# A change to a kernel

A Trainium2 kernel in raw Bass. Each change is traced through the code before it is run; then its result is given, and at the end why.

## The inputs

From the reference program:

~~~python
kernel_name = 'mk_lm_tower_d4_tok_ids512_r4_46eee4'
~~~

The reference program's inputs, by name, type and shape:

~~~text
x: int32 [2, 1024]
L0_tok_feature_table: float32 [121, 37]
L0_tok_special_embed: float32 [4, 128]
L0_tok_W1: float32 [37, 64]
L0_tok_b1: float32 [64]
L0_tok_W2: float32 [64, 128]
L0_tok_b2: float32 [128]
L0_attn_Wq: float32 [128, 128]
L0_attn_bq: float32 [128]
L0_attn_Wk: float32 [128, 128]
L0_attn_bk: float32 [128]
L0_attn_Wv: float32 [128, 128]
L0_attn_bv: float32 [128]
L0_ffn_fc1_w: float32 [512, 128]
L0_ffn_fc1_b: float32 [512]
L0_ffn_fc2_w: float32 [64, 512]
L0_ffn_fc2_b: float32 [64]
L1_attn_w_attn: float32 [128, 1544]
L1_attn_w_proj: float32 [512, 128]
L1_ffn_ln_g: float32 [128]
L1_ffn_ln_b: float32 [128]
L1_ffn_w_r: float32 [8, 128]
L1_ffn_b_r: float32 [8]
L1_ffn_W1: float32 [8, 128, 512]
L1_ffn_b1: float32 [8, 512]
L1_ffn_W2: float32 [8, 512, 128]
L1_ffn_b2: float32 [8, 128]
L2_attn_w_qkv: float32 [384, 128]
L2_attn_w_proj: float32 [128, 128]
L2_attn_b_proj: float32 [128]
L2_ffn_pos_w: float32 [128, 1, 3]
L2_ffn_pos_b: float32 [128]
L2_ffn_qkv_w: float32 [384, 128]
L2_ffn_qkv_b: float32 [384]
L2_ffn_wo_w: float32 [128, 128]
L2_ffn_wo_b: float32 [128]
L3_attn_Lambda_re: float32 [64]
L3_attn_Lambda_im: float32 [64]
L3_attn_B: float32 [64, 128, 2]
L3_attn_C: float32 [128, 64, 2]
L3_attn_D: float32 [128]
L3_attn_log_step: float32 [64]
L3_ffn_gate_w: float32 [128, 16]
L3_ffn_gate_b: float32 [16]
L3_ffn_shared_w1: float32 [128, 192]
L3_ffn_shared_b1: float32 [192]
L3_ffn_shared_w2: float32 [96, 128]
L3_ffn_shared_b2: float32 [128]
L3_ffn_shared_act: float32 [5]
L3_ffn_expert_w1: float32 [16, 128, 192]
L3_ffn_expert_b1: float32 [16, 192]
L3_ffn_expert_w2: float32 [16, 96, 128]
L3_ffn_expert_b2: float32 [16, 128]
L3_ffn_expert_act: float32 [16, 5]
~~~

## The kernel

This version passes the check below. Parts that the changes do not touch are left out, as marked.

~~~python
from contextlib import ExitStack
import numpy as np
import concourse.bass as bass
from concourse import mybir
F32 = mybir.dt.float32
I32 = mybir.dt.int32
ACT = mybir.ActivationFunctionType
ALU = mybir.AluOpType
AX = mybir.AxisListType
P = 128
D = 128
B = 2
S = 1024
N = B * S
TILES = N // P
CH = S // P
VOC = 121
EPS = 1e-5
BANK = 512
# ... lines 20 to 30 left out
class Core:
    pass
# ... lines 33 to 36 left out
RET_H, RET_D = 8, 64
CONST_COLS = {"ident": 128, "interp": 128, "pairmean": 128, "one": 128, "sel8": 8 * 128, "ropecos": S, "ropesin": S,
              "expand": 256, "pid": 1, "quarter": 4, "lower8": 64, "lower16": 256}
def constants():
    out = {}
    out["ident"] = np.eye(P, dtype=np.float32)
    half, pos = D // 2, np.linspace(0.0, 1.0, D, dtype=np.float32) * np.float32(D // 2 - 1)
# ... lines 44 to 49 left out
    pair = np.arange(D) // 2
# ... lines 51 to 69 left out
def layernorm(nc, m, name, src, dst, dstT, gain=None, shift=None):
    with ExitStack() as ctx:
# ... lines 72 to 75 left out
        chain, var_ready, pool_step, normed, turned = (sem(x) for x in ("chain", "var_ready", "pool_step", "normed", "turned"))
# ... lines 77 to 121 left out
def load_stage(nc, m, w):
    with ExitStack() as ctx:
# ... lines 124 to 136 left out
        turned, copied = sem("w_turned"), sem("w_copied")
# ... lines 138 to 191 left out
def stage_l0_tables(nc, m, w):
    with ExitStack() as ctx:
        def sb(name, shape, dt=F32):
            return ctx.enter_context(nc.sbuf_tensor(f"l0_{name}", shape, dt))
# ... lines 196 to 199 left out
        qT, kT, v = sb("qT", [P, VOC]), sb("kT", [P, VOC]), sb("v", [VOC, D + 1])
# ... lines 201 to 212 left out
        ps_s = ctx.enter_context(nc.psum_tensor("l0_ps_s", [P, BANK], F32))
# ... lines 214 to 290 left out
        def _(dve):
            steps = [0]
# ... lines 293 to 336 left out
def stage_l0_ffn(nc, m, w):
    NP = N // 2
    with ExitStack() as ctx:
        def sb(name, shape, dt=F32):
            return ctx.enter_context(nc.sbuf_tensor(f"l0f_{name}", shape, dt))
# ... lines 342 to 346 left out
        ps_s = ctx.enter_context(nc.psum_tensor("l0f_ps_s", [P, 2, BANK], F32))
        ps_h = ctx.enter_context(nc.psum_tensor("l0f_ps_h", [P, 2, BANK], F32))
        ps_c = ctx.enter_context(nc.psum_tensor("l0f_ps_c", [P, 2, BANK], F32))
        ps_o = ctx.enter_context(nc.psum_tensor("l0f_ps_o", [P, 2, BANK], F32))
        pairs_summed, pairs_copied = sem("pairs_summed"), sem("pairs_copied")
        hid_ready, hid_done, out_ready, out_done, dup = (sem(x) for x in ("hid_ready", "hid_done", "out_ready", "out_done", "dup"))
# ... lines 353 to 388 left out
        def _(act):
# ... lines 390 to 392 left out
            for i in range(8):
                b, c = i // 4, i % 4
                act.wait_ge(hid_ready, i + 1)
                act.activation(hid[:, c, b * BANK:(b + 1) * BANK], ps_h[:, i % 2, :], ACT.Gelu,
                               bias=m.fc1_b[:, c:c + 1]).then_inc(hid_done, 1)
# ... lines 398 to 416 left out
        def sb(name, shape, dt=F32):
            return ctx.enter_context(nc.sbuf_tensor(f"l1_{name}", shape, dt))
# ... lines 419 to 428 left out
def l1_gates(nc, m, r):
    with ExitStack() as ctx:
        def sb(name, shape, dt=F32):
            return ctx.enter_context(nc.sbuf_tensor(f"l1g_{name}", shape, dt))
# ... lines 433 to 490 left out
        def _(dve):
            steps = [0]
# ... lines 493 to 509 left out
            for b in range(B):
                lg = ps_g[0:RET_H, 2 * b:2 * b + 2, :].rearrange("p g n -> p (g n)")
                to = r.LT[0:RET_H, b * S:(b + 1) * S]
# ... lines 513 to 529 left out
def l1_heads(nc, m, r):
# ... lines 531 to 534 left out
    with ExitStack() as ctx:
        def sb(name, shape, dt=F32):
            return ctx.enter_context(nc.sbuf_tensor(f"l1h_{name}", shape, dt))
# ... lines 538 to 573 left out
        def _(pe):
# ... lines 575 to 578 left out
            with pe.Fori(0, B) as b:
                def rope(hp, n):
                    job, kind, half = 4 * hp + n, n // 2, n % 2
# ... lines 582 to 659 left out
        def _(dve):
            for signal in (a_used, b_used, k_ready, *wide_free, y_used, diag_ready):
                dve.sem_inc(signal, FROM)
            with dve.Fori(0, B) as b:
                def rope(hp, n):
                    job, half = 4 * hp + n, n % 2
# ... lines 666 to 681 left out
                def gap(h, _):
# ... lines 683 to 690 left out
                    dve.sem_inc(wide_free[job % 2], 1)
                def off(h, j):
# ... lines 693 to 697 left out
                    dve.tensor_tensor(sq[:, h % 2, OFF[j]:OFF[j] + width].rearrange("p (i t) -> p i t", t=P),
                                      wide[:, job % 2, 0:width].rearrange("p (i t) -> p i t", t=P),
                                      r.keyfade[:, bass.ds(b, 1), j, j + 1:CH, h].rearrange("p a i -> p (a i)").unsqueeze(2)
                                      .broadcast_to([P, CH - 1 - j, P]), ALU.mult).then_inc(scaled, 1)
                    dve.wait_ge(scaled, b * 7 * RET_H + 7 * h + j + 1)
                    dve.sem_inc(wide_free[job % 2], 1)
# ... lines 704 to 742 left out
        def _(act):
            with act.Fori(0, B) as b:
# ... lines 745 to 747 left out
                def diag(h, _):
# ... lines 749 to 753 left out
                    act.sem_inc(wide_free[job % 2], 1)
# ... lines 755 to 762 left out
                for g in range(CH // 2):
# ... lines 764 to 766 left out
                    act.activation(yT[:, g % 2, :, :].rearrange("p e n -> p (e n)"), wide[:, job % 2, :], ACT.Copy).then_inc(yT_ready, 1)
                    act.wait_ge(yT_ready, b * 4 + g + 1)
                    act.sem_inc(wide_free[job % 2], 1)
        @block.gpsimd
        def _(pool):
# ... lines 772 to 774 left out
            pool.sem_inc(q_ready, FROM)
# ... lines 776 to 795 left out
def router(nc, m, r, name, E, wrT, lower, extra):
    G = E + extra
    with ExitStack() as ctx:
        def sb(x, shape, dt=F32):
            return ctx.enter_context(nc.sbuf_tensor(f"{name}_{x}", shape, dt))
# ... lines 801 to 807 left out
        logits, exps, dve_step, turned, copied, biased, bias_used, b2_in = (
            sem(k) for k in ("logits", "exps", "dve_step", "turned", "copied", "biased", "bias_used", "b2_in"))
# ... lines 810 to 816 left out
        def _(pe):
# ... lines 818 to 822 left out
            ins.then_inc(logits, 1)
            pe.wait_ge(dve_step, 12)
            for t in range(TILES):
                ins = pe.transpose(ps_g[0:G, t // 4, (t % 4) * P:(t % 4 + 1) * P], r.gates[:, t, :], m.ident)
                if t % 4 == 3:
                    ins.then_inc(turned, 1)
# ... lines 829 to 838 left out
        def _(act):
            act.wait_ge(dve_step, 4)
            act.activation(r.gates[:, :, 0:E], lg[:, :, :], ACT.Exp).then_inc(exps, 1)
            for g in range(4):
                act.wait_ge(turned, g + 1)
                act.activation(gT[:, g * BANK:(g + 1) * BANK], ps_g[0:G, g, :], ACT.Copy).then_inc(copied, 1)
        @block.vector
        def _(dve):
            steps = [0]
            def link(ins):
                steps[0] += 1
                ins.then_inc(dve_step, 1)
                dve.wait_ge(dve_step, steps[0])
# ... lines 852 to 855 left out
            dve.wait_ge(logits, 1)
# ... lines 857 to 879 left out
def l1_experts(nc, m, r):
    E, UNITS = 8, 8
    with ExitStack() as ctx:
        def sb(name, shape, dt=F32):
            return ctx.enter_context(nc.sbuf_tensor(f"l1e_{name}", shape, dt))
# ... lines 885 to 894 left out
        def _(sp):
            with sp.Fori(0, E // 2) as it:
                for k in range(2):
                    e = it * 2 + k
                    sp.wait_ge(down_ready, FROM + it * UNITS)
                    sp.dma_start(w1[:, k, :], r.W1_dram[bass.ds(e, 1), :, :].rearrange("e p f -> p (e f)")).then_inc(slot_in[k], 16)
                    sp.dma_start(w2[:, k, :, :], r.W2_dram[bass.ds(e, 1), :, :].rearrange("e (c p) d -> p (e c) d", p=P)).then_inc(slot_in[k], 16)
# ... lines 902 to 904 left out
        def _(pe):
            pe.sem_inc(down_ready, FROM)
# ... lines 907 to 930 left out
        def _(act):
            act.sem_inc(hid_ready, FROM)
            act.activation(prime[:, :], m.pid, ACT.Gelu)
            with act.Fori(0, E // 2) as it:
                for u in range(UNITS):
                    act.wait_ge(down_ready, FROM + it * UNITS + max(u - 1, 0))
                    for c in range(4):
                        act.wait_ge(up_ready, it * 32 + 4 * u + c + 1)
                        act.activation(hid[:, u % 2, c, :], ps_u[:, c, :], ACT.Gelu, bias=b1[:, u // 4, c:c + 1]).then_inc(hid_ready, 1)
        @block.vector
        def _(dve):
            dve.sem_inc(down_used, FROM)
# ... lines 943 to 954 left out
        def sb(name, shape, dt=F32):
            return ctx.enter_context(nc.sbuf_tensor(f"l1f_{name}", shape, dt))
# ... lines 957 to 980 left out
def stage_l2_attn(nc, m, w):
    H, HW, ROLL, WIN = 8, 16, 32, 64
    with ExitStack() as ctx:
        def sb(name, shape, dt=F32):
            return ctx.enter_context(nc.sbuf_tensor(f"l2_{name}", shape, dt))
# ... lines 986 to 1001 left out
        oT = sb("oT", [P, S])
# ... lines 1003 to 1005 left out
        ps_t = ctx.enter_context(nc.psum_tensor("l2_ps_t", [P, BANK], F32))
        ps_g = ps_q[:, :, 0:2 * P].rearrange("p q (a n) -> p q a n", a=2)
        ps_o = ctx.enter_context(nc.psum_tensor("l2_ps_o", [P, BANK], F32))
        qkv_ready, qkv_in, qk_ready = (sem(x) for x in ("qkv_ready", "qkv_in", "qk_ready"))
        dve_step, exps, o_ready, o_turned, oT_in, moved, yT_in, out_ready, out_used = (
            sem(x) for x in ("dve_step", "exps", "o_ready", "o_turned", "oT_in", "moved", "yT_in", "out_ready", "out_used"))
# ... lines 1012 to 1014 left out
        def _(pe):
            pe.wait_ge(const_in, 32)
            for signal in (moved, out_ready, o_turned):
                pe.sem_inc(signal, FROM)
            for b in range(B):
                for g in range(2 * b, 2 * b + 2):
# ... lines 1021 to 1028 left out
                    pe.wait_ge(o_ready, FROM + g + 1)
                    if g >= 1:
                        pe.wait_ge(oT_in, g)
                    for t in range(4):
                        ins = pe.transpose(ps_t[:, t * P:(t + 1) * P], o[:, t, :], m.ident)
                    ins.then_inc(o_turned, 1)
                pe.wait_ge(oT_in, 2 * b + 2)
# ... lines 1036 to 1042 left out
                for g in range(2 * b, 2 * b + 2):
                    if g >= 1:
                        pe.wait_ge(out_used, g)
# ... lines 1046 to 1049 left out
                    ins.then_inc(out_ready, 1)
        @block.scalar
        def _(act):
            act.activation(prime[:, :], m.pid, ACT.Exp, scale=-1.0)
            with act.Fori(0, B) as b:
                for half in range(2):
                    g = b * 2 + half
                    act.wait_ge(qkv_ready, g + 1)
                    act.wait_ge(o_ready, FROM + g)
                    act.activation(qkv[:, :, :], ps_q[:, :, 0:3 * D], ACT.Copy).then_inc(qkv_in, 1)
                    act.wait_ge(dve_step, FROM + g * STEPS + 6)
                    act.activation(e[:, :, :, :], s[:, :, :, :], ACT.Exp, scale=float(HW) ** -0.5).then_inc(exps, 1)
                    act.wait_ge(o_turned, FROM + g + 1)
                    act.wait_ge(moved, FROM + b)
                    if half == 0:
                        act.activation(oT[:, S - ROLL:S], ps_t[:, 0:ROLL], ACT.Copy)
                        act.activation(oT[:, 0:BANK - ROLL], ps_t[:, ROLL:BANK], ACT.Copy).then_inc(oT_in, 1)
                    else:
                        act.activation(oT[:, BANK - ROLL:S - ROLL], ps_t[:, :], ACT.Copy).then_inc(oT_in, 1)
                act.wait_ge(moved, FROM + b + 1)
                act.wait_ge(out_ready, FROM + b * 2)
                of = ps_g.rearrange("p q a (k r) -> p q a k r", r=8)
                to = yT[:, ROLL:ROLL + S].rearrange("p (k h r) -> p k h r", h=H, r=8)
                for h in range(H):
                    act.activation(to[:, 0:15, h, :], of[:, h // 2, h % 2, 0:15, :], ACT.Copy)
                for half in range(2):
                    place = (to[:, 15, 0:4, :] if half == 0 else yT[:, 0:ROLL].rearrange("p (h r) -> p h r", r=8))
# ... lines 1077 to 1079 left out
        def _(pool):
            with pool.Fori(0, 2 * B) as g:
                pool.wait_ge(qkv_in, g + 1)
                for t in range(4):
                    pool.wait_ge(dve_step, FROM + g * STEPS + max(t - 1, 0))
                    q = qkv[:, t, 0:D].rearrange("p (h d) -> p h d", h=H).unsqueeze(2).broadcast_to([P, H, H, HW])
                    k = qkv[:, t, D:2 * D].rearrange("p (h d) -> p h d", h=H).unsqueeze(1).broadcast_to([P, H, H, HW])
                    pool.tensor_tensor(qk[:, t % 2, :, :, :], q, k, ALU.mult).then_inc(qk_ready, 1)
        @block.vector
        def _(dve):
            for signal in (o_ready, dve_step):
                dve.sem_inc(signal, FROM)
            with dve.Fori(0, B) as b:
                for half in range(2):
                    g = b * 2 + half
                    steps = [0]
                    def link(ins):
                        steps[0] += 1
                        ins.then_inc(dve_step, 1)
                        dve.wait_ge(dve_step, FROM + g * STEPS + steps[0])
# ... lines 1100 to 1104 left out
                    wide_mx = mx1.unsqueeze(2).broadcast_to([P, 4 * H, H])
# ... lines 1106 to 1111 left out
                    dve.wait_ge(o_turned, FROM + g)
                    for t in range(4):
                        a = e[:, t, :, :].unsqueeze(2).broadcast_to([P, H, HW, H])
                        v = qkv[:, t, 2 * D:3 * D].rearrange("p (g d) -> p d g", g=H).unsqueeze(1).broadcast_to([P, H, HW, H])
                        link(dve.tensor_tensor(av[:, t % 2, :, :, :], a, v, ALU.mult))
                        link(dve.tensor_reduce(o[:, t, :], av[:, t % 2, :, :, :].rearrange("p h d g -> p (h d) g"), AX.X, ALU.add))
                    dve.sem_inc(o_ready, 1)
                for half in range(2):
                    g = b * 2 + half
                    dve.wait_ge(out_ready, FROM + g + 1)
                    hh = m.h[:, bass.ds(g * 4, 4), :]
                    dve.tensor_tensor(hh, hh, ps_o[:, :].rearrange("p (t d) -> p t d", t=4), ALU.add).then_inc(out_used, 1)
TOPK = 16
TH, TW = 8, 16
def stage_l2_ffn(nc, m, w):
    layernorm(nc, m, "ln_l2f", m.h, m.xn, m.xnT)
    with ExitStack() as ctx:
        def sb(name, shape, dt=F32):
            return ctx.enter_context(nc.sbuf_tensor(f"t_{name}", shape, dt))
        r = Core()
        r.xc = sb("xc", [P, N])
        r.v = sb("v", [P, TILES, TH, TW + 1])
        r.wpad = sb("wpad", [P, 2, 2, P])
        r.bpad = sb("bpad", [P, 2, 2])
        r.wo_b = sb("wo_b", [1, D])
        topk_prepare(nc, m, r, w)
        topk_attend(nc, m, r)
def topk_prepare(nc, m, r, w):
    with ExitStack() as ctx:
        def sb(name, shape, dt=F32):
            return ctx.enter_context(nc.sbuf_tensor(f"tp_{name}", shape, dt))
# ... lines 1143 to 1151 left out
        def _(sp):
# ... lines 1153 to 1155 left out
            sp.dma_start(r.wo_b[:, :], row(w["L2_ffn_wo_b"])).then_inc(loaded, 16)
            sp.wait_ge(loaded, 64)
        @block.gpsimd
        def _(pool):
            pool.memset(r.v[:, :, :, TW:TW + 1], 1.0)
            pool.memset(r.wpad[:, :, :, :], 0.0).then_inc(pool_step, 1)
# ... lines 1162 to 1164 left out
            for kind in range(2):
                pool.tensor_copy(r.wpad[:, kind, :, :].rearrange("p g (h x) -> p (g h) x", x=32)[:, :, 0:TW],
                                 m.wqkv3[:, kind, :].rearrange("p (gh d) -> p gh d", d=TW)).then_inc(pool_step, 1)
                pool.tensor_copy(brow[:, kind, :, :].rearrange("p g (h x) -> p (g h) x", x=32)[:, :, 0:TW],
                                 qkvb[:, kind * D:(kind + 1) * D].rearrange("p (gh d) -> p gh d", d=TW)).then_inc(pool_step, 1)
        @block.tensor
        def _(pe):
            pe.wait_ge(pool_step, 6)
            for n in range(4):
                ins = pe.matmul(ps_b[:, n:n + 1], brow[0:1, n // 2, n % 2, :], m.one[0:1, 0:1], start=True, stop=True)
            ins.then_inc(b_ready, 1)
            pe.wait_ge(dve_step, 6)
            for t in range(TILES):
                if t >= 2:
                    pe.wait_ge(v_done, t - 1)
                pe.matmul(ps_v[:, t % 2, 0:D], r.xc[:, t * P:(t + 1) * P], m.wqkv3[:, 2, :], start=True, stop=False)
                pe.matmul(ps_v[:, t % 2, 0:D], m.one[0:1, :], qkvb[:, 2 * D:3 * D], start=False, stop=True).then_inc(v_ready, 1)
        @block.scalar
        def _(act):
            for t in range(TILES):
                act.wait_ge(v_ready, t + 1)
                act.activation(r.v[:, t, :, 0:TW], ps_v[:, t % 2, 0:D].rearrange("p (h d) -> p h d", h=TH), ACT.Copy).then_inc(v_done, 1)
        @block.vector
        def _(dve):
            steps = [0]
            def link(ins):
                steps[0] += 1
                ins.then_inc(dve_step, 1)
                dve.wait_ge(dve_step, steps[0])
            dve.wait_ge(loaded, 64)
            mid = posw[:, 1:2]
            link(dve.tensor_scalar(mid, mid, 1.0, None, ALU.add))
            link(dve.tensor_scalar(r.xc[:, :], m.xnT[:, :], mid, posb[:, 0:1], ALU.mult, ALU.add))
            for b in range(B):
                a, z = b * S, (b + 1) * S
                link(dve.scalar_tensor_tensor(r.xc[:, a + 1:z], m.xnT[:, a:z - 1], posw[:, 0:1], r.xc[:, a + 1:z], ALU.mult, ALU.add))
                link(dve.scalar_tensor_tensor(r.xc[:, a:z - 1], m.xnT[:, a + 1:z], posw[:, 2:3], r.xc[:, a:z - 1], ALU.mult, ALU.add))
            dve.wait_ge(b_ready, 1)
            dve.tensor_copy(r.bpad[:, :, :].rearrange("p a b -> p (a b)"), ps_b[:, 0:4])
def topk_attend(nc, m, r):
    SC = float(D) ** -0.5
    PAIR, FIRST, AHEAD = 2 * TH, 8, 3
    KEPT = 4
    nc.disable_value_cache = True
    with ExitStack() as ctx:
# ... lines 1210 to 1216 stand in the diff
        left = sb("left", [P, 4, S])
        ex = sb("ex", [P, 4, S])
        exT = sb("exT", [P, 2, CH, P])
        acc = sb("acc", [P, 2, P])
        rden, o, oT = sb("rden", [P, TH]), sb("o", [P, D]), sb("oT", [P, D])
        prime = sb("prime", [P, 1])
        ps_s = ctx.enter_context(nc.psum_tensor("ta_ps_s", [P, 2, S], F32))
        ps_t = ctx.enter_context(nc.psum_tensor("ta_ps_t", [P, S], F32))
        ps_o = ctx.enter_context(nc.psum_tensor("ta_ps_o", [P, BANK], F32))
        ps_p = ctx.enter_context(nc.psum_tensor("ta_ps_p", [P, BANK], F32))
        proj_ready, proj_done, q_in, v_in = sem("proj_ready"), sem("proj_done"), sem("q_in"), sem("v_in")
        max_done = [sem("first_max"), sem("second_max")]
        s_ready, s_free, first_out, left_ready, left_exp, kept, turned, exT_in = (
            sem(x) for x in ("s_ready", "s_free", "first_out", "left_ready", "left_exp", "kept", "turned", "exT_in"))
        acc_out, acc_turned = sem("acc_out"), sem("acc_turned")
# ... lines 1232 to 1407 stand in the diff
                    dve.wait_ge(rden_ready, tile + 1)
# ... lines 1409 to 1424 stand in the diff
        def sb(name, shape, dt=F32):
            return ctx.enter_context(nc.sbuf_tensor(f"l3_{name}", shape, dt))
        r = Core()
        r.B, r.C, r.D = sb("B", [ST, D, 2]), sb("C", [P, ST, 2]), sb("D", [P, 1])
        r.par = sb("par", [P, 3])
        r.w1, r.w2, r.v1, r.v2, r.dd = (sb(x, [P, P]) for x in ("w1", "w2", "v1", "v2", "dd"))
        r.cos, r.sin, r.fade = sb("cos", [P, S]), sb("sin", [P, S]), sb("fade", [P, 1])
        r.par_in = signals(nc, m, "l3_")("par_in")
        with nc.Block() as block:
            @block.sync
            def _(sp):
                for half in range(2):
                    for i, name in enumerate(("Lambda_re", "Lambda_im", "log_step")):
                        sp.dma_start(r.par[half * ST:(half + 1) * ST, i:i + 1], col(w["L3_attn_" + name]),
                                     allow_slow_non_contiguous=True).then_inc(r.par_in, 16)
                sp.dma_start(r.B[:, :, :], w["L3_attn_B"]).then_inc(r.par_in, 16)
                sp.dma_start(r.C[:, :, :], w["L3_attn_C"]).then_inc(r.par_in, 16)
                sp.dma_start(r.D[:, :], col(w["L3_attn_D"]), allow_slow_non_contiguous=True).then_inc(r.par_in, 16)
        r.n_par = 9 * 16
        layernorm(nc, m, "ln_l3a", m.h, m.xn, m.xnT)
        ssm_prepare(nc, m, r, ST)
        ssm_run(nc, m, r)
def ssm_prepare(nc, m, r, ST):
    with ExitStack() as ctx:
        def sb(name, shape, dt=F32):
            return ctx.enter_context(nc.sbuf_tensor(f"l3p_{name}", shape, dt))
        small = sb("small", [P, 32])
        names = ("step angle turns r half sh sr c s a b den t1 t2 gr gi magr pc ps").split()
        v = {name: small[:, i:i + 1] for i, name in enumerate(names)}
        power = sb("power", [P, 2, 12])
        tmp = sb("tmp", [P, 2, S // 2])
        bbar = sb("bbar", [ST, 2, D])
        tb = sb("tb", [ST, 2, D])
        x1, x2 = sb("x1", [P, 2, ST]), sb("x2", [P, 2, ST])
        ps_b = ctx.enter_context(nc.psum_tensor("l3p_ps_b", [P, BANK], F32))
        ps_c = ctx.enter_context(nc.psum_tensor("l3p_ps_c", [P, BANK], F32))
        sem = signals(nc, m, "l3p_")
        dve_step, act_step, outs, turned, x_ready = (sem(k) for k in ("dve_step", "act_step", "outs", "turned", "x_ready"))
        TWO_PI = 2.0 * np.pi
        TWO_PI_HI = 6.28125
        ROUND = 12582912.0
        PI_BELOW = 3.1415925
        block = ctx.enter_context(nc.Block())
        @block.scalar
        def _(act):
            act.wait_ge(r.par_in, r.n_par)
            act.activation(v["step"], r.par[:, 2:3], ACT.Exp).then_inc(act_step, 1)
            act.wait_ge(act_step, 1)
            act.activation(r.fade[:, :], r.par[:, 0:1], ACT.Exp, scale=v["step"]).then_inc(act_step, 1)
            act.wait_ge(dve_step, 7)
            act.activation(v["sr"], v["r"], ACT.Sin).then_inc(act_step, 1)
            act.activation(v["sh"], v["half"], ACT.Sin).then_inc(act_step, 1)
            act.wait_ge(turned, 1)
            act.activation(r.w1[:, :], ps_b[:, 0:P], ACT.Copy)
            act.activation(r.w2[:, 0:ST], ps_b[:, ST:2 * ST], ACT.Copy)
            act.activation(r.w2[:, ST:P], ps_b[:, 0:ST], ACT.Copy, scale=-1.0)
            act.activation(r.v1[:, :], ps_c[:, 0:P], ACT.Copy)
            act.activation(r.v2[:, :], ps_c[:, P:2 * P], ACT.Copy)
        @block.gpsimd
        def _(pool):
# ... lines 1485 to 1489 left out
            pool.tensor_scalar(r.dd[:, :], m.ident, r.D[:, 0:1], None, ALU.mult).then_inc(x_ready, 1)
        @block.tensor
        def _(pe):
            pe.wait_ge(x_ready, 1)
            pe.transpose(ps_c[:, 0:P], x1[:, :, :].rearrange("p a s -> p (a s)"), m.ident)
            pe.transpose(ps_c[:, P:2 * P], x2[:, :, :].rearrange("p a s -> p (a s)"), m.ident)
            pe.wait_ge(outs, 1)
            pe.transpose(ps_b[:, 0:ST], bbar[:, 0, :], m.ident[0:ST, 0:ST])
            pe.transpose(ps_b[:, ST:P], bbar[:, 1, :], m.ident[0:ST, 0:ST]).then_inc(turned, 1)
        @block.vector
        def _(dve):
            steps = [0]
            def link(ins):
                steps[0] += 1
                ins.then_inc(dve_step, 1)
                dve.wait_ge(dve_step, steps[0])
            re, im = r.par[:, 0:1], r.par[:, 1:2]
            dve.wait_ge(act_step, 1)
            link(dve.tensor_tensor(v["angle"], im, v["step"], ALU.mult))
# ... lines 1509 to 1513 left out
            link(dve.tensor_scalar(v["half"], v["r"], 0.5, None, ALU.mult))
# ... lines 1515 to 1547 left out
def ssm_run(nc, m, r):
    JOBS = N // BANK
    with ExitStack() as ctx:
        def sb(name, shape, dt=F32):
            return ctx.enter_context(nc.sbuf_tensor(f"l3r_{name}", shape, dt))
# ... lines 1553 to 1557 left out
        ps_o = ctx.enter_context(nc.psum_tensor("l3r_ps_o", [P, 2, BANK], F32))
        bu_ready, bu_used, z_ready, y_ready, u_ready, v_ready, out_ready, out_used = (
            sem(k) for k in ("bu_ready", "bu_used", "z_ready", "y_ready", "u_ready", "v_ready", "out_ready", "out_used"))
        block = ctx.enter_context(nc.Block())
        @block.tensor
        def _(pe):
# ... lines 1564 to 1569 left out
            for j in range(JOBS):
# ... lines 1571 to 1574 left out
                if j >= 2:
                    pe.wait_ge(out_used, j - 1)
# ... lines 1577 to 1581 left out
                ins.then_inc(out_ready, 1)
        @block.vector
        def _(dve):
            def add(j):
                dve.wait_ge(out_ready, j + 1)
                hh = m.h[:, 4 * j:4 * j + 4, :]
                dve.tensor_tensor(hh, hh, ps_o[:, j % 2, :].rearrange("p (t d) -> p t d", t=4), ALU.add).then_inc(out_used, 1)
            for j in range(JOBS):
# ... lines 1590 to 1600 left out
                if j >= 2:
                    dve.wait_ge(out_ready, j - 1)
# ... lines 1603 to 1607 left out
        def _(pool):
            for j in range(JOBS):
                k, c = j % 2, slice((j % 2) * BANK, (j % 2 + 1) * BANK)
                pool.wait_ge(y_ready, j + 1)
                if j >= 2:
                    pool.wait_ge(out_ready, j - 1)
                pool.tensor_tensor(v[:, k, :], y[:, j, :], r.sin[:, c], ALU.mult).then_inc(v_ready, 1)
L3_E, L3_I = 16, 96
def stage_l3_ffn(nc, m, w):
    G = L3_E + 1
    with ExitStack() as ctx:
        def sb(name, shape, dt=F32):
            return ctx.enter_context(nc.sbuf_tensor(f"l3f_{name}", shape, dt))
# ... lines 1621 to 1630 left out
        with nc.Block() as block:
            @block.sync
            def _(sp):
                sp.dma_start(r.gate_w[:, :], w["L3_ffn_gate_w"]).then_inc(r.s_router, 16)
                sp.dma_start(r.b_r[:, :], row(w["L3_ffn_gate_b"])).then_inc(r.s_router, 16)
                sp.dma_start(r.raw_act[:, 0:L3_E, :], w["L3_ffn_expert_act"].rearrange("(o e) a -> o e a", o=1)
                             .broadcast_to([P, L3_E, 5])).then_inc(r.s_par, 16)
                sp.dma_start(r.raw_act[:, L3_E, :], row(w["L3_ffn_shared_act"]).broadcast_to([P, 5])).then_inc(r.s_par, 16)
# ... lines 1639 to 1644 left out
def l3_expert_scalars(nc, m, r):
    G = L3_E + 1
    with ExitStack() as ctx:
        size, ex = (ctx.enter_context(nc.sbuf_tensor(f"l3s_{x}", [P, G, 2], F32)) for x in ("size", "ex"))
        ps = ctx.enter_context(nc.psum_tensor("l3s_ps", [P, BANK], F32))
        sem = signals(nc, m, "l3s_")
        turned, dve_step, act_step = (sem(x) for x in ("turned", "dve_step", "act_step"))
        block = ctx.enter_context(nc.Block())
        @block.tensor
        def _(pe):
# ... lines 1655 to 1658 left out
            ins.then_inc(turned, 1)
        @block.scalar
        def _(act):
            act.wait_ge(dve_step, 1)
            act.activation(ex[:, :, :], size[:, :, :], ACT.Exp, scale=-1.0).then_inc(act_step, 1)
            act.wait_ge(dve_step, 2)
            act.activation(ex[:, :, :], ex[:, :, :], ACT.Ln).then_inc(act_step, 1)
        @block.vector
        def _(dve):
            steps = [0]
            def link(ins):
                steps[0] += 1
                ins.then_inc(dve_step, 1)
                dve.wait_ge(dve_step, steps[0])
# ... lines 1673 to 1679 left out
            dve.wait_ge(turned, 1)
# ... lines 1681 to 1688 left out
def l3_experts(nc, m, r, w):
    G, GROUPS = L3_E + 1, 4
    UNITS = 2 * GROUPS
    LOOPS = L3_E // 2
    with ExitStack() as ctx:
        def sb(name, shape, dt=F32):
            return ctx.enter_context(nc.sbuf_tensor(f"l3e_{name}", shape, dt))
# ... lines 1696 to 1726 left out
        def _(pe):
# ... lines 1728 to 1746 left out
            for signal in (u_ready, down_ready):
                pe.sem_inc(signal, FROM)
# ... lines 1749 to 1758 left out
        def _(act):
            def unit(it, u):
# ... lines 1761 to 1763 left out
                if g == 0:
                    act.activation(limit[:, (u // GROUPS) % 2, :], r.u_limit[:, bass.ds(e, 1), :].rearrange("p a k -> p (a k)"),
                                   ACT.Copy).then_inc(limit_in, 1)
                act.activation(up_[:, g, :], ps_u[0:L3_I, u % 2, :], ACT.Identity, bias=r.u_bias[:, bass.ds(e, 1)]).then_inc(u_out, 1)
                act.wait_ge(g_clipped, n + 1)
                act.nop(nofuse=True)
                act.activation(sig[:, g, :], gate[:, g, :], ACT.Sigmoid, bias=r.ag_bias[:, bass.ds(e, 1)],
                               scale=r.raw_act[0:L3_I, bass.ds(e, 1), 0]).then_inc(sig_ready, 1)
# ... lines 1772 to 1793 left out
        def _(dve):
# ... lines 1795 to 1817 left out
            dve.sem_inc(down_free, 2)
# ... lines 1819 to 1833 left out
def tower_memory(nc, m, ctx):
    def sb(name, shape, dt=F32):
        return ctx.enter_context(nc.sbuf_tensor(name, shape, dt))
    m.consts = sb("consts", [P, sum(CONST_COLS.values())])
    at, part = 0, {}
# ... lines 1839 to 1841 left out
    m.ident, m.interp, m.pairmean, m.one, m.sel8 = (part[x] for x in ("ident", "interp", "pairmean", "one", "sel8"))
# ... lines 1843 to 1848 left out
    m.wqkv2, m.wproj2, m.wqkv3, m.wo = sb("wqkv2", [P, 3, D]), sb("wproj2", [P, D]), sb("wqkv3", [P, 3, D]), sb("wo", [P, D])
# ... lines 1850 to 1854 left out
    def sb(name, shape, dt=F32):
        return ctx.enter_context(nc.sbuf_tensor(name, shape, dt))
# ... lines 1857 to 1902 left out
~~~

## The check

Each version is built for the chip and then run in the instruction-level simulator with its race detector on. The run must end, and the outputs must be finite and agree with the reference within bounds. A version can fail by a data race, a semaphore race, a deadlock, NaN or inf, wrong values, a read of memory that it has not written, or a refusal by the build. The simulator fills memory that was never written with NaN and refuses most reads of bytes that still belong to an earlier tile.

## Change 1, to the kernel above

~~~diff
--- before.py
+++ after.py
@@ -1210,7 +1210,7 @@
         def sb(name, shape, dt=F32):
             return ctx.enter_context(nc.sbuf_tensor(f"ta_{name}", shape, dt))
         sem = signals(nc, m, "ta_")
-        qT, kT = sb("qT", [P, 2, S]), sb("kT", [P, 2, S])
+        qT, kT = sb("qT", [P, 2, N]), sb("kT", [P, 2, N])
         vseq = sb("vseq", [P, CH, TH, 2 * TW])
         qz = sb("qz", [P, 2, TH, P])
         top, ntop = sb("top", [P, 2, 2, 8]), sb("ntop", [P, 4])
@@ -1232,176 +1232,178 @@
         values_done, rden_ready, o_ready, o_turned, oT_in, out_ready, out_used = (
             sem(x) for x in ("values_done", "rden_ready", "o_ready", "o_turned", "oT_in", "out_ready", "out_used"))
         block = ctx.enter_context(nc.Block())
-        PAIRS = CH // 2
-        def sequence(eng, b, step):
-            def place(tp):
-                return eng.snap(b * (PAIRS * PAIR) + tp * PAIR), eng.snap(b * CH + tp * 2), tp * (2 * P)
-            item0, tile0, query0 = place(0)
+        PAIRS = TILES // 2
+        def place(eng, pair):
+            at = Core()
+            at.pair, at.item0, at.tile0 = pair, pair * PAIR, pair * 2
+            at.key0 = [(pair + k) // (PAIRS // B) * S for k in range(2)]
+            if not isinstance(pair, int):
+                at.item0, at.tile0 = eng.snap(at.item0), eng.snap(at.tile0)
+                if eng is nc.tensor:
+                    at.key0 = [eng.snap(x) for x in at.key0]
+            return at
+        def steps(eng, step):
             for i in range(FIRST):
-                step(item0, tile0, query0, i, False)
-            with eng.Fori(0, PAIRS - 1) as tp:
-                item0, tile0, query0 = place(tp)
+                step(place(eng, 0), i, False)
+            with eng.Fori(0, PAIRS - 1) as pair:
+                at = place(eng, pair)
                 for i in range(FIRST, PAIR + FIRST):
-                    step(item0, tile0, query0, i, False)
-            item0, tile0, query0 = place(PAIRS - 1)
+                    step(at, i, False)
             for i in range(FIRST, PAIR + FIRST):
-                step(item0, tile0, query0, i, True)
+                step(place(eng, PAIRS - 1), i, True)
         @block.tensor
         def _(pe):
-            with pe.Fori(0, B) as b:
-                def logits(item0, tile0, i):
-                    h, odd, n = i % TH, (i // TH) % 2, item0 + i
-                    grp = h // 4
+            def logits(at, i):
+                h, odd, n = i % TH, (i // TH) % 2, at.item0 + i
+                grp = h // 4
+                if h == 0:
+                    pe.wait_ge(q_in, at.tile0 + (i // TH + 1))
+                pe.wait_ge(s_free, n + 1)
+                for half in range(2):
+                    ins = pe.matmul(ps_s[:, i % 2, half * BANK:(half + 1) * BANK], qz[:, odd, h, :],
+                                    kT[:, grp, bass.ds(at.key0[i // PAIR] + half * BANK, BANK)], start=True, stop=True)
+                ins.then_inc(s_ready, 1)
+            def step(at, i, last):
+                h, n = i % TH, at.item0 + i
+                if i + AHEAD < PAIR or not last:
+                    logits(at, i + AHEAD)
+                if i >= TH and h == 1:
+                    tile = at.tile0 + (i // TH - 1)
+                    pe.wait_ge(acc_out, tile + 2)
+                    pe.wait_ge(out_used, tile + 1)
+                    for grp in range(2):
+                        ins = pe.transpose(ps_p[:, grp * P:(grp + 1) * P], acc[:, grp, :], m.ident)
+                    ins.then_inc(acc_turned, 1)
+                if i >= TH and h == 4:
+                    tile = at.tile0 + (i // TH - 1)
+                    pe.wait_ge(o_ready, tile + 1)
+                    pe.transpose(ps_p[:, 0:P], o[:, :], m.ident).then_inc(o_turned, 1)
+                if i >= TH and h == 5:
+                    tile = at.tile0 + (i // TH - 1)
+                    pe.wait_ge(oT_in, tile + 1)
+                    pe.matmul(ps_p[:, 0:P], oT[:, :], m.wo[:, :], start=True, stop=False)
+                    pe.matmul(ps_p[:, 0:P], m.one[0:1, :], r.wo_b[:, :], start=False, stop=True).then_inc(out_ready, 1)
+                if i < PAIR or not last:
+                    pe.wait_ge(kept, n + (KEPT + 1))
+                    for j in range(CH):
+                        ins = pe.transpose(ps_t[:, j * P:(j + 1) * P], ex[:, i % 4, j * P:(j + 1) * P], m.ident)
+                    ins.then_inc(turned, 1)
+                if i < PAIR or not last:
+                    pe.wait_ge(exT_in, n + 1)
+                    if i % PAIR == 0:
+                        pe.wait_ge(v_in, at.pair + (i // PAIR + 2))
                     if h == 0:
-                        pe.wait_ge(q_in, tile0 + (i // TH + 1))
-                    pe.wait_ge(s_free, n + 1)
-                    for half in range(2):
-                        ins = pe.matmul(ps_s[:, i % 2, half * BANK:(half + 1) * BANK], qz[:, odd, h, :],
-                                        kT[:, grp, half * BANK:(half + 1) * BANK], start=True, stop=True)
-                    ins.then_inc(s_ready, 1)
-                def step(item0, tile0, query0, i, last):
-                    h, n = i % TH, item0 + i
-                    if i + AHEAD < PAIR or not last:
-                        logits(item0, tile0, i + AHEAD)
-                    if i >= TH and h == 1:
-                        tile = tile0 + (i // TH - 1)
-                        pe.wait_ge(acc_out, tile + 2)
-                        pe.wait_ge(out_used, tile + 1)
-                        for grp in range(2):
-                            ins = pe.transpose(ps_p[:, grp * P:(grp + 1) * P], acc[:, grp, :], m.ident)
-                        ins.then_inc(acc_turned, 1)
-                    if i >= TH and h == 4:
-                        tile = tile0 + (i // TH - 1)
-                        pe.wait_ge(o_ready, tile + 1)
-                        pe.transpose(ps_p[:, 0:P], o[:, :], m.ident).then_inc(o_turned, 1)
-                    if i >= TH and h == 5:
-                        tile = tile0 + (i // TH - 1)
-                        pe.wait_ge(oT_in, tile + 1)
-                        pe.matmul(ps_p[:, 0:P], oT[:, :], m.wo[:, :], start=True, stop=False)
-                        pe.matmul(ps_p[:, 0:P], m.one[0:1, :], r.wo_b[:, :], start=False, stop=True).then_inc(out_ready, 1)
-                    if i < PAIR or not last:
-                        pe.wait_ge(kept, n + (KEPT + 1))
-                        for j in range(CH):
-                            ins = pe.transpose(ps_t[:, j * P:(j + 1) * P], ex[:, i % 4, j * P:(j + 1) * P], m.ident)
-                        ins.then_inc(turned, 1)
-                    if i < PAIR or not last:
-                        pe.wait_ge(exT_in, n + 1)
-                        if h == 0:
-                            pe.wait_ge(acc_out, tile0 + (i // TH + 1))
-                        a, grp = 32 * (h % 4), h // 4
-                        for j in range(CH):
-                            ins = pe.matmul(ps_o[a:a + 2 * TW, grp * P:(grp + 1) * P], vseq[:, j, h, :], exT[:, i % 2, j, :],
-                                            start=(j == 0), stop=(j == CH - 1))
-                        if h == TH - 1:
-                            ins.then_inc(values_done, 1)
-                pe.wait_ge(out_used, b * CH + 1)
-                for n in range(8):
-                    kind, grp, half = n // 4, (n // 2) % 2, n % 2
-                    pe.wait_ge(proj_done, b * 8 + (n + 1))
-                    pe.matmul(ps_p[:, :], r.wpad[:, kind, grp, :], r.xc[:, bass.ds(b * S + half * BANK, BANK)],
-                              start=True, stop=True).then_inc(proj_ready, 1)
-                pe.wait_ge(proj_done, b * 8 + 9)
-                pe.wait_ge(v_in, b + 2)
-                for i in range(AHEAD):
-                    logits(pe.snap(b * (PAIRS * PAIR)), pe.snap(b * CH), i)
-                sequence(pe, b, step)
+                        pe.wait_ge(acc_out, at.tile0 + (i // TH + 1))
+                    a, grp = 32 * (h % 4), h // 4
+                    for j in range(CH):
+                        ins = pe.matmul(ps_o[a:a + 2 * TW, grp * P:(grp + 1) * P], vseq[:, j, h, :], exT[:, i % 2, j, :],
+                                        start=(j == 0), stop=(j == CH - 1))
+                    if h == TH - 1:
+                        ins.then_inc(values_done, 1)
+            for n in range(4 * B * 2):
+                kind, grp, g = n // 8, (n // 4) % 2, n % 4
+                if n >= 4:
+                    pe.wait_ge(proj_done, n - 3)
+                pe.matmul(ps_s[:, (n // 2) % 2, (n % 2) * BANK:(n % 2 + 1) * BANK], r.wpad[:, kind, grp, :],
+                          r.xc[:, g * BANK:(g + 1) * BANK], start=True, stop=True).then_inc(proj_ready, 1)
+            pe.wait_ge(proj_done, 16)
+            for i in range(AHEAD):
+                logits(place(pe, 0), i)
+            steps(pe, step)
         @block.scalar
         def _(act):
-            def all_exp(item0, i):
-                act.wait_ge(first_out, item0 + (i + 1))
+            def fetch_values(tile):
+                act.activation(vseq[:, :, :, 0:TW + 1], r.v[:, bass.ds(tile, CH), :, :], ACT.Copy).then_inc(v_in, 1)
+            def all_exp(at, i):
+                act.wait_ge(first_out, at.item0 + (i + 1))
                 act.nop(nofuse=True)
                 act.activation(ex[:, i % 4, :], ps_s[:, i % 2, :], ACT.Exp, bias=ntop[:, i % 4:i % 4 + 1], scale=SC).then_inc(s_free, 1)
-            def turn(item0, i):
-                act.wait_ge(turned, item0 + (i + 1))
+            def turn(at, i):
+                act.wait_ge(turned, at.item0 + (i + 1))
                 act.activation(exT[:, i % 2, :, :].rearrange("p j q -> p (j q)"), ps_t[:, :], ACT.Copy).then_inc(exT_in, 1)
-            def step(item0, tile0, query0, i, last):
-                h, n = i % TH, item0 + i
+            def step(at, i, last):
+                h, n = i % TH, at.item0 + i
                 if i + 1 < PAIR or not last:
-                    all_exp(item0, i + 1)
+                    all_exp(at, i + 1)
                 if i < PAIR or not last:
                     act.wait_ge(left_ready, n + 1)
                     act.activation(left[:, i % 4, :], left[:, i % 4, :], ACT.Exp, bias=ntop[:, i % 4:i % 4 + 1], scale=SC).then_inc(left_exp, 1)
                 if i >= TH and h == 1:
-                    act.wait_ge(values_done, tile0 + i // TH)
+                    act.wait_ge(values_done, at.tile0 + i // TH)
                     act.activation(acc[:, :, :].rearrange("p g q -> p (g q)"), ps_o[:, 0:2 * P], ACT.Copy).then_inc(acc_out, 1)
                 if i >= TH and h == 5:
-                    act.wait_ge(o_turned, tile0 + i // TH)
+                    act.wait_ge(o_turned, at.tile0 + i // TH)
                     act.activation(oT[:, :], ps_p[:, 0:P], ACT.Copy).then_inc(oT_in, 1)
                 if 1 <= i <= PAIR or (i > PAIR and not last):
-                    turn(item0, i - 1)
+                    turn(at, i - 1)
+                if i == PAIR and not last:
+                    act.wait_ge(values_done, at.tile0 + 2)
+                    act.nop(nofuse=True)
+                    fetch_values((at.pair + 1) // (PAIRS // B) * CH)
             act.activation(prime[:, :], m.pid, ACT.Exp, scale=-1.0)
-            act.sem_inc(proj_done, 1)
             act.sem_inc(s_free, 2)
             act.sem_inc(acc_out, 1)
-            with act.Fori(0, B) as b:
-                for n in range(8):
-                    kind, grp, half = n // 4, (n // 2) % 2, n % 2
-                    act.wait_ge(proj_ready, b * 8 + n + 1)
-                    act.nop(nofuse=True)
-                    to = (qT, kT)[kind]
-                    act.activation(to[:, grp, half * BANK:(half + 1) * BANK], ps_p[:, :], ACT.Identity,
-                                   bias=r.bpad[:, kind, grp:grp + 1]).then_inc(proj_done, 1)
-                act.wait_ge(v_in, b + 1)
-                act.nop(nofuse=True)
-                act.activation(vseq[:, :, :, 0:TW + 1], r.v[:, bass.ds(b * CH, CH), :, :],
-                               ACT.Copy).then_inc(v_in, 1)
-                act.wait_ge(proj_done, b * 8 + 9)
-                all_exp(act.snap(b * (PAIRS * PAIR)), 0)
-                sequence(act, b, step)
+            for n in range(4 * B * 2):
+                kind, grp, g = n // 8, (n // 4) % 2, n % 4
+                act.wait_ge(proj_ready, n + 1)
+                act.activation((qT, kT)[kind][:, grp, g * BANK:(g + 1) * BANK], ps_s[:, (n // 2) % 2, (n % 2) * BANK:(n % 2 + 1) * BANK],
+                               ACT.Identity, bias=r.bpad[:, kind, grp:grp + 1]).then_inc(proj_done, 1)
+            act.wait_ge(v_in, 1)
+            fetch_values(0)
+            all_exp(place(act, 0), 0)
+            steps(act, step)
         @block.gpsimd
         def _(pool):
-            def query(tile_rel, query0):
+            def query(at, tile_rel):
                 for grp in range(2):
                     ins = pool.tensor_tensor(qz[:, tile_rel % 2, 4 * grp:4 * grp + 4, :],
-                                             qT[:, grp, bass.ds(query0 + tile_rel * P, P)].unsqueeze(1).broadcast_to([P, 4, P]),
+                                             qT[:, grp, bass.ds(at.pair * (2 * P) + tile_rel * P, P)].unsqueeze(1).broadcast_to([P, 4, P]),
                                              m.quarter.unsqueeze(2).broadcast_to([P, 4, P]), ALU.mult)
                 ins.then_inc(q_in, 1)
-            def step(item0, tile0, query0, i, last):
+            def step(at, i, last):
                 if i % TH == 3 and (i < TH or not last):
-                    query(i // TH + 1, query0)
+                    query(at, i // TH + 1)
                 if i < PAIR or not last:
-                    pool.wait_ge(left_exp, item0 + (i + 1))
+                    pool.wait_ge(left_exp, at.item0 + (i + 1))
                     pool.tensor_tensor(ex[:, i % 4, :], ex[:, i % 4, :], left[:, i % 4, :], ALU.subtract).then_inc(kept, 1)
             pool.memset(vseq[:, :, :, :], 0.0).then_inc(v_in, 1)
             pool.sem_inc(kept, KEPT)
-            with pool.Fori(0, B) as b:
-                pool.wait_ge(proj_done, b * 8 + 9)
-                pool.nop(nofuse=True)
-                query(0, 0)
-                sequence(pool, b, step)
+            pool.wait_ge(proj_done, 16)
+            query(place(pool, 0), 0)
+            steps(pool, step)
         @block.vector
         def _(dve):
-            def first_max(item0, i):
-                dve.wait_ge(s_ready, item0 + (i + 1))
+            def first_max(at, i):
+                dve.wait_ge(s_ready, at.item0 + (i + 1))
                 dve.nop(nofuse=True)
                 dve.max(top[:, i % 2, 0, :], ps_s[:, i % 2, :]).then_inc(max_done[0], 1)
-            def first_replace(item0, i):
-                dve.wait_ge(max_done[0], item0 + (i + 1))
+            def first_replace(at, i):
+                dve.wait_ge(max_done[0], at.item0 + (i + 1))
                 dve.tensor_scalar(ntop[:, i % 4:i % 4 + 1], top[:, i % 2, 0, 0:1], -SC, None, ALU.mult)
-                dve.wait_ge(kept, item0 + (i + 1))
+                dve.wait_ge(kept, at.item0 + (i + 1))
                 dve.nop(nofuse=True)
                 dve.match_replace(left[:, i % 4, :], top[:, i % 2, 0, :], ps_s[:, i % 2, :], -BIG).then_inc(first_out, 1)
-            def second_max(item0, i):
-                dve.wait_ge(first_out, item0 + (i + 1))
+            def second_max(at, i):
+                dve.wait_ge(first_out, at.item0 + (i + 1))
                 dve.nop(nofuse=True)
                 dve.max(top[:, i % 2, 1, :], left[:, i % 4, :]).then_inc(max_done[1], 1)
-            def second_replace(item0, i):
-                dve.wait_ge(max_done[1], item0 + (i + 1))
+            def second_replace(at, i):
+                dve.wait_ge(max_done[1], at.item0 + (i + 1))
                 dve.nop(nofuse=True)
                 dve.match_replace(left[:, i % 4, :], top[:, i % 2, 1, :], left[:, i % 4, :], -BIG).then_inc(left_ready, 1)
-            def step(item0, tile0, query0, i, last):
+            def step(at, i, last):
                 h = i % TH
                 more, here = i + 1 < PAIR or not last, i < PAIR or not last
                 if more:
-                    first_max(item0, i + 1)
+                    first_max(at, i + 1)
                 if here:
-                    second_max(item0, i)
+                    second_max(at, i)
                 if more:
-                    first_replace(item0, i + 1)
+                    first_replace(at, i + 1)
                 if here:
-                    second_replace(item0, i)
+                    second_replace(at, i)
                 if i >= TH and h == 3:
-                    tile = tile0 + (i // TH - 1)
+                    tile = at.tile0 + (i // TH - 1)
                     out = ps_p[:, 0:2 * P].rearrange("p (h d) -> p h d", h=TH)
                     dve.wait_ge(acc_turned, tile + 1)
                     dve.reciprocal(rden[:, :], out[:, :, TW]).then_inc(rden_ready, 1)
@@ -1409,16 +1411,14 @@
                     dve.tensor_tensor(o[:, :].rearrange("p (h d) -> p h d", h=TH), out[:, :, 0:TW],
                                       rden[:, :].unsqueeze(2).broadcast_to([P, TH, TW]), ALU.mult).then_inc(o_ready, 1)
                 if i >= TH and h == 7:
-                    tile = tile0 + (i // TH - 1)
+                    tile = at.tile0 + (i // TH - 1)
                     dve.wait_ge(out_ready, tile + 1)
                     hh = m.h[:, bass.ds(tile, 1), :]
                     dve.tensor_tensor(hh, hh, ps_p[:, 0:P].unsqueeze(1), ALU.add).then_inc(out_used, 1)
             dve.sem_inc(out_used, 1)
-            with dve.Fori(0, B) as b:
-                item0 = dve.snap(b * (PAIRS * PAIR))
-                first_max(item0, 0)
-                first_replace(item0, 0)
-                sequence(dve, b, step)
+            first_max(place(dve, 0), 0)
+            first_replace(place(dve, 0), 0)
+            steps(dve, step)
 def stage_l3_attn(nc, m, w):
     ST = 64
     with ExitStack() as ctx:
~~~

### Trace

1. Hunks in order.
- `qT, kT` go from `[P, 2, S]` to `[P, 2, N]`.
- `PAIRS` goes from 4 per sequence to 8 overall. `place`/`steps` replace `sequence`, and `key0` is a new index.
- PE: the loop over b goes. `logits` reads `kT` at `key0`, a `v_in` wait appears inside `step`, and the projections move from `ps_p` to the four banks of `ps_s`.
- ACT: `fetch_values` refills `vseq` once per pair. The projection loop becomes static and the extra `proj_done` increment goes.
- Pool: `query` indexes `qT` by global pair, and there is one wait on `proj_done` 16.
- DVE: only renamed indices and the outer loop removed.

2. Space. Growth is 2 × 2 × 1024 × 4 = 16384 bytes per partition. The tensors of `topk_attend` now hold 32768 (`qT`, `kT`) + 8192 (`vseq`) + 8192 (`qz`) + 144 + 16384 (`left`) + 16384 (`ex`) + 8192 (`exT`) + 1024 + 1060 = 92340. The `t_` tensors add 8192 + 8704 + 2048 + 16 + 512 = 19472. `consts` has 4165 columns, 16660 bytes. `m.h`, `m.xn` and `m.xnT` at 2048 floats each come to 24576, and the four printed weights to 4096. That is 157144 of the roughly 208 KiB the Trainium skill's SBUF page leaves usable. About 54 KiB remain for the permanent tensors in left-out lines, so the full total cannot be formed. Nothing printed overruns. PSUM is unchanged: 4 + 2 + 1 + 1 = 8 banks.

3. Projections. For n = 0..15 the bank is `(n // 2) % 2`, `n % 2`, that is n % 4. n = 0..3 write fresh banks. n = 4 waits `proj_done` ≥ 1, which is ACT's read of n = 0; n = 15 waits 12, which is the read of n = 11, same bank. Each ACT read waits `proj_ready, n + 1`. No two engines share a bank. The columns are g = 0..3 times 512 = 0..2047, inside both `r.xc` and the new `qT`/`kT`. n // 8 selects q then k, and (n // 4) % 2 selects the group, matching `r.bpad[:, kind, grp:grp + 1]`. Each output is 512 fp32, one bank.

4. Can logits overwrite a bank that ACT still reads? `pe.wait_ge(proj_done, 16)` stands before the first `logits`, and all sixteen increments are ACT's own. The former increment by one is gone and no wait now counts on it. `pe.wait_ge(out_used, b * CH + 1)` is also removed, but it protected `ps_p`, which projections no longer touch. The first transpose into `ps_p` still waits `out_used` ≥ 1.

5. Item coverage. The prologue runs i = 0..7 of pair 0. The loop runs pair 0..6 with i = 8..23, items 8..119. The epilogue at pair 7 (item0 = 112) runs i = 8..23, where i = 8..15 give items 120..127. Logits start with 0..2; step i issues i + 3, so loop pair 6 ends at item 96 + 26 = 122. The epilogue issues while i + 3 < 16, items 123..127. No gap and no duplicate.

6. Keys. For pair 3, `key0` is [0, 1024]: items i < 16 read sequence 0, and i = 16..26 belong to pair 4 and read columns from 1024. i // 16 is at most 1, so the list is long enough. Pair 6 gives [1024, 1024], with end 1024 + 512 + 512 = 2048, in bounds. Pair 7 has `key0[1]` = 2048, but the epilogue only calls logits for i < 16, so it is never used. These bounds close the out-of-range question.

7. Queries. The initial query is tile 0 and i = 3 gives tile 1. The loop at i = 11 and 19 gives relative tiles 2 and 3; pair 6 gives starts 1536 + 256 = 1792 and 1920, with end 2048. The epilogue issues none (`i < TH or not last`). That is sixteen in all. `q_in` at item 16 must be 3, supplied by i = 11, while PE asks at step 13. Does the write to `qz` slot 0 at i = 11 meet live readers? Pool has passed `left_exp` for item 10, which follows `s_ready` of item 10 through DVE and ACT, after items 0..7. The Trainium skill's TensorE page says matmuls complete in program order. Closed.

8. Values semaphore. The pool memset brings `v_in` to 1. ACT waits 1 and `fetch_values(0)` makes it 2. In the loop at i = 16, pair p makes it p + 3. PE waits at i = 0: 0 + 0 + 2 = 2; at i = 16: p + 1 + 2 = p + 3. For p = 0 this is 3, for p = 3 it is 6, for p = 6 it is 9. The pool increment precedes every ACT one through ACT's wait, so no count is ambiguous.

9. Contents of `vseq`. At p = 3 the start is 4 // 4 × 8 = 8, so tiles 8..15 are fetched before item 64; other trips refetch the same sequence. p = 6 gives 7 // 4 × 8 = 8, with end 16 = `TILES`. Columns 17..31 stay zero from the memset. Overwrite: ACT waits `values_done` ≥ tile0 + 2, which is the last value matmul of item 15 of this pair. PE's next read waits `v_in`. Both directions are ordered.

10. Does that new wait deadlock? ACT step 16 does `all_exp(17)`, the left exponential of 16, `turn(15)`, then waits. PE step 15 first needs `s_free` ≥ item0 + 19, which `all_exp(16)` supplied in ACT step 15. It then needs `kept` for item 15, which Pool supplies from ACT step 15's `left_exp`. It transposes, and `turn(15)` answers before the wait. The item 15 matmuls then need nothing more from ACT. For `all_exp(17)`, PE issued logits 17 in step 14, and DVE's `first_replace(17)` needs `kept` ≥ item0 + 18 = 4 + (items up to 13). No cycle.

11. PE step 16 next waits `exT_in` for item 16, given in ACT step 17, and `acc_out` ≥ tile0 + 3, given in the same ACT step before `turn(16)`. That `acc` copy needs `values_done` tile0 + 2, already met. Consistent.

12. Startup: `s_free` is 2, so logits 2 waits for `all_exp(0)`, reached after ACT's projections and the first fetch. `kept` starts at 4, `acc_out` at 1, `out_used` at 1. DVE's first maximum waits `s_ready`, which follows the projections. The final `out_used` chain has `ds(tile, 1)` with tile 14 and 15 as integers, in bounds.

13. Operands. The new run-time indices are `(pair + k) // 4 * S` on PE and the same form times 8 on ACT. Whether the builder lowers the floor division is not settled by a printed line; products and sums of loop values already appear. ACT's fetch has the wait, then `nop(nofuse=True)`, then the instruction, as for the removed dynamic copy. The PE waits stay on engine queues.

14. Forecast: no ordering or value fault was found. The riskiest new access is the refill of `vseq` in mid-stream, closed by `act.wait_ge(values_done, at.tile0 + 2)` and PE's `v_in` wait. The residual risk is a build refusal, from the division of a loop register or from permanent SBUF in left-out lines. A pass is expected.

Verdict before the run: it passes the check (chance of passing: 87 in 100).

### Result

The version passed the check.

## Why change 1 passed

A near version deadlocked:

~~~text
DeadlockException: Deadlock detected!
simulate(): machine quiescent with 38 timeline(s) still parked — deadlock:
  Core 0: PE waits for ACT, ACT waits for PE.
  The program has branches, so an instruction said to be still to come may never run.
  Core 0: PE is stuck at I-7178 (Matmult, kernel.py:1299): ta_exT_in (Sem144) is 15 a
~~~

From that version to this one:

~~~diff
--- before.py
+++ after.py
@@ -1329,8 +1329,4 @@
                     act.wait_ge(left_ready, n + 1)
                     act.activation(left[:, i % 4, :], left[:, i % 4, :], ACT.Exp, bias=ntop[:, i % 4:i % 4 + 1], scale=SC).then_inc(left_exp, 1)
-                if i == PAIR and not last:
-                    act.wait_ge(values_done, at.tile0 + 2)
-                    act.nop(nofuse=True)
-                    fetch_values((at.pair + 1) // (PAIRS // B) * CH)
                 if i >= TH and h == 1:
                     act.wait_ge(values_done, at.tile0 + i // TH)
@@ -1341,4 +1337,8 @@
                 if 1 <= i <= PAIR or (i > PAIR and not last):
                     turn(at, i - 1)
+                if i == PAIR and not last:
+                    act.wait_ge(values_done, at.tile0 + 2)
+                    act.nop(nofuse=True)
+                    fetch_values((at.pair + 1) // (PAIRS // B) * CH)
             act.activation(prime[:, :], m.pid, ACT.Exp, scale=-1.0)
             act.sem_inc(s_free, 2)
~~~

The most fragile point is where the once-per-pair refill of `vseq` sits in ACT's `step`. At `i == PAIR`, ACT waits `act.wait_ge(values_done, at.tile0 + 2)`. That count comes from the last value matmul of item 15 of the pair, and PE issues that matmul only after `pe.wait_ge(exT_in, n + 1)`. The matching increment is ACT's own `turn(at, i - 1)`, which is `turn(at, 15)` in the same step. In this version the `turn` line precedes the wait, so PE can finish item 15 and release ACT.

The near version has the same four lines above the `turn`. In pair 0, fifteen turns (items 0 to 14) are done, `exT_in` is 15, and item 15 needs 16. ACT meanwhile waits for `values_done` 2. The message shows this: "PE waits for ACT, ACT waits for PE", with PE at a Matmult and `ta_exT_in` at 15. It does not print ACT's wait; from the code that is the `values_done` one.

The deciding rule comes from the code: one in-order queue must not wait on a result that needs an increment it issues later. The contents stay safe because the same wait covers the old readers, and `pe.wait_ge(v_in, at.pair + (i // PAIR + 2))` holds item 16 until the refill is done.

The trace in hindsight. The forecast was right. Step 10 decided it: it followed ACT step 16 through `turn(15)` and then the wait, the very order that the near version reverses; steps 8 and 9 closed the data side. Recounted: `v_in` ends at 9, sixteen queries, items 0 to 127, and 157144 bytes for the tensors listed. Step 2 took widths of `m.h`, `m.xn` and `m.xnT` that are not printed and left the total open; step 13 left open whether the floor division on a loop value is lowered. The pass settles both for this build: the kernel fits and the division is accepted, with values within the check's bounds. Behaviour on a chip is not run.

To carry over. When a buffer refill is moved inside a software-pipelined step, list what the same engine must still issue before the awaited last reader can finish, and check that each such instruction precedes the new wait in that engine's queue.
